# A change to a kernel

A Trainium2 kernel in raw Bass. Each change is traced through the code before it is run; then its result is given, and at the end why.

## The inputs

From the reference program:

~~~python
kernel_name = 'mk_conv_preact_d2_conv_nhwc64_2f6f09'
~~~

The reference program's inputs, by name, type and shape:

~~~text
x: float32 [1, 512, 512, 64]
L0_conv_sequence_mask: int32 [1, 512]
L0_conv_norm_w: float32 [64]
L0_conv_norm_b: float32 [64]
L0_conv_left_w: float32 [64, 64]
L0_conv_left_b: float32 [64]
L0_conv_right_w: float32 [64, 64]
L0_conv_right_b: float32 [64]
L0_conv_lgate_w: float32 [64, 64]
L0_conv_lgate_b: float32 [64]
L0_conv_rgate_w: float32 [64, 64]
L0_conv_rgate_b: float32 [64]
L0_conv_ogate_w: float32 [64, 64]
L0_conv_ogate_b: float32 [64]
L0_conv_onorm_w: float32 [64]
L0_conv_onorm_b: float32 [64]
L0_conv_out_w: float32 [64, 64]
L0_conv_out_b: float32 [64]
L1_conv_w_real: float32 [64, 64, 12, 12]
L1_conv_w_imag: float32 [64, 64, 12, 12]
~~~

## The kernel

This version passes the check below. Parts that the changes do not touch are left out, as marked.

~~~python
from contextlib import ExitStack
import numpy as np
import concourse.bass as bass
from concourse import mybir
F32 = mybir.dt.float32
F32R = mybir.dt.float32r
I32 = mybir.dt.int32
ALU = mybir.AluOpType
ACT = mybir.ActivationFunctionType
AX = mybir.AxisListType
P = 128
L = 512
C = 64
G = 32
CG = C // G
MODES = 12
M2 = 2 * MODES
TOK = L * L
TR = 8
NT = L // TR
UN = TR // 2
WT = L // P
# ... lines 23 to 30 stand in the diff
TG = 4
GW = RG * H
BG = 4
RING = 4
UB = 2 * BG
UNITS = L // 2
NBLK = UNITS // UB
LEAD = 16
def host_tables():
    pos = np.arange(L)[:, None] * np.arange(MODES)[None, :] * (2 * np.pi / L)
# ... lines 41 to 43 left out
    by_slot = fourier.reshape(P // RG, WS, M2)
    basis_rows = np.einsum("rs,ptm->rptsm", row, by_slot).reshape(P, WS, RG * M2).astype(np.float32)
# ... lines 46 to 48 left out
    inverse_columns = np.zeros((RG, P // RG, WS, RG, P // RG), np.float32)
    for r in range(RG):
        inverse_columns[r, :M2, :, r, :] = inverse.reshape(M2, P // RG, WS).transpose(0, 2, 1)
    pick = np.zeros((P, P), np.float32)
    pick[:4] = np.tile(np.kron(np.eye(2), np.ones((1, C))), (2, 1))
    half = np.arange(P) // C
    same = (half[:, None] == half[None, :]).astype(np.float32)
    centre = (np.eye(P) - same / C).astype(np.float32)
    group = np.arange(C) // CG
    pair = (group[:, None] == group[None, :]).astype(np.float32) / CG
    return {
# ... lines 60 to 64 left out
        "t_inverse_columns": inverse_columns.reshape(P, WS, P),
# ... lines 66 to 68 left out
class Tools:
    def __init__(self, nc, ctx, phase):
        self.nc, self.ctx, self.phase = nc, ctx, phase
    def sb(self, name, shape, dt=F32):
        return self.ctx.enter_context(self.nc.sbuf_tensor(f"{self.phase}_{name}", shape, dt))
    def ps(self, name, shape):
        n = int(np.prod(shape[1:]))
        banks = -(-n // 512)
        whole = self.ctx.enter_context(self.nc.psum_tensor(f"{self.phase}_{name}_ps", [shape[0], banks * 512], F32))
        view = whole[:, 0:n]
        if len(shape) == 2:
            return view
        names = "abcd"[:len(shape) - 1]
        return view.rearrange(f"p ({' '.join(names)}) -> p {' '.join(names)}", **dict(zip(names, shape[1:])))
    def sem(self, name):
        return self.ctx.enter_context(self.nc.semaphore(f"{self.phase}_{name}"))
def chained(eng, sem, start=0):
    n = [start]
    def link(instruction):
        n[0] += 1
        instruction.then_inc(sem, 1)
        eng.wait_ge(sem, n[0])
    return link
# ... lines 92 to 105 stand in the diff
        ones_set = t.sem("ones_set")
        chunk_done = t.sem("chunk_done")
# ... lines 108 to 114 stand in the diff
        w_raw_bd = t.sb("w_raw_bd", [P, 5, P])
        w_full = t.sb("w_full", [P, 3, P])
        nw = t.sb("nw", [P, 1])
        nb = t.sb("nb", [P, 1])
        bias_in = t.sb("bias_in", [P, 5])
        centre = t.sb("centre", [P, P])
        onw = t.sb("onw", [P, 1])
        onb = t.sb("onb", [P, 1])
        out_b = t.sb("out_b", [P, 1])
        ow_bd = t.sb("ow_bd", [P, P])
# ... lines 125 to 133 left out
        rstd = t.sb("rstd", [P, G])
        scale = t.sb("scale", [P, G])
        shift = t.sb("shift", [P, G])
        root = t.sb("root", [P, G])
# ... lines 138 to 152 left out
        for i, n in enumerate(names):
            for h in range(2):
                loads.append((w_raw[h * C:(h + 1) * C, i, :], ins[f"L0_conv_{n}_w"]))
        for h in range(2):
            rows = slice(h * C, (h + 1) * C)
            def col(v):
                return v.rearrange("(c o) -> c o", o=1)
            loads.append((nw[rows, :], col(ins["L0_conv_norm_w"])))
            loads.append((nb[rows, :], col(ins["L0_conv_norm_b"])))
            loads.append((onw[rows, :], col(ins["L0_conv_onorm_w"])))
            loads.append((ow[rows, :], ins["L0_conv_out_w"]))
            loads.append((onb[rows, :], col(ins["L0_conv_onorm_b"])))
            loads.append((out_b[rows, :], col(ins["L0_conv_out_b"])))
            for i, n in enumerate(names):
                loads.append((bias_in[rows, i:i + 1], col(ins[f"L0_conv_{n}_b"])))
        loads.append((keep.basis_rows[:, :, :], tab["t_basis_rows"]))
        loads.append((pick[:, :], tab["t_pick"]))
        loads.append((mask_col[:, :], ins["L0_conv_sequence_mask"].rearrange("a (p t) -> (a p) t", t=WT)))
        loads.append((mask_row[:, :], ins["L0_conv_sequence_mask"]))
        loads.append((centre[:, :], tab["t_centre"]))
        loads.append((keep.ident[:, :], tab["t_ident"]))
        loads.append((keep.basis[:, :, :], tab["t_basis"]))
        loads.append((keep.pair[:, :], tab["t_pair"]))
# ... lines 176 to 187 stand in the diff
            pool.memset(ow_bd[:, :], 0.0).then_inc(pool_set, 1)
            pool.memset(keep.eps[:, :], EPS).then_inc(pool_set, 1)
            pool.memset(w_full[:, :, :], 0.0).then_inc(pool_set, 1)
            pool.memset(keep.w2_bd[:, :], 0.0).then_inc(pool_set, 1)
            pool.memset(ones_row[:, :], 1.0).then_inc(pool_set, 1)
            pool.memset(keep.ones[:, :], 1.0).then_inc(pool_set, 1)
            pool.memset(ones[:, :], 1.0 / P).then_inc(ones_set, 1)
        @block.scalar
        def _(act):
# ... lines 197 to 201 left out
        def _(pe):
            pe.wait_ge(loaded, DMA * len(loads))
            pe.wait_ge(scaled_ready, 1)
            pe.matmul(w_ps[:, :, :], centre[:, :], w_scaled[:, :, :], start=True, stop=True)
            pe.matmul(ow_ps[:, :], centre[:, :], ow_scaled[:, :], start=True, stop=True)
            pe.wait_ge(raw_ready, 1)
            for i in range(5):
                pe.matmul(b_ps[:, i:i + 1], w_raw_bd[:, i, :], nb[:, :], start=True, stop=True)
            pe.wait_ge(pool_set, 7)
            pe.matmul(c_ps[:, :], ow_bd[:, :], onb[:, :], start=True, stop=True)
            pe.wait_ge(row_ready, 1)
# ... lines 213 to 234 stand in the diff
            dve.tensor_scalar(w_scaled[:, :, :], w_raw[:, :, :], nw[:, 0:1], None, ALU.mult).then_inc(scaled_ready, 1)
            for h in range(2):
                rows = slice(h * C, (h + 1) * C)
                dve.tensor_copy(ow_bd[rows, h * C:(h + 1) * C], ow[rows, :])
                last = dve.tensor_copy(w_raw_bd[rows, :, h * C:(h + 1) * C], w_raw[rows, :, :])
            last.then_inc(raw_ready, 1)
            dve.tensor_copy(keep.pick[:, :], pick[:, :])
            dve.tensor_copy(maskf_row[:, :], mask_row[:, :]).then_inc(row_ready, 1)
            link(dve.tensor_copy(maskf_col[:, :], mask_col[:, :]))
            dve.tensor_tensor(keep.mask_sq[:, :], maskf_col[:, :], maskf_col[:, :], ALU.mult)
            dve.wait_ge(products, 1)
            for h in range(2):
                rows = slice(h * C, (h + 1) * C)
                dve.tensor_copy(w_full[rows, 2, h * C:(h + 1) * C], w_ps[rows, 4, :])
                dve.tensor_copy(keep.w2_bd[rows, h * C:(h + 1) * C], ow_ps[rows, :])
            for h in range(2):
                rows = slice(h * C, (h + 1) * C)
                dve.tensor_copy(w_full[:, 0, rows], w_ps[:, 2 * h, :])
                dve.tensor_copy(w_full[:, 1, rows], w_ps[:, 2 * h + 1, :])
                dve.tensor_tensor(keep.b_val[rows, :], b_ps[rows, 2 * h:2 * h + 1], bias_in[rows, 2 * h:2 * h + 1], ALU.add)
                dve.tensor_tensor(keep.b_gate[rows, :], b_ps[rows, 2 * h + 1:2 * h + 2],
                                  bias_in[rows, 2 * h + 1:2 * h + 2], ALU.add)
            dve.tensor_tensor(keep.b_out[:, :], b_ps[:, 4:5], bias_in[:, 4:5], ALU.add)
            dve.tensor_tensor(keep.c_col[:, :], c_ps[:, :], out_b[:, :], ALU.add)
            link(dve.tensor_copy(mask_wide[:, :], m_ps[:, :]))
            for i, (w_high, w_low) in enumerate((keep.w_val, keep.w_gate, keep.w_og)):
                link(dve.tensor_copy(w_high[:, :], w_full[:, i, :]))
                dve.tensor_tensor(w_low[:, :], w_full[:, i, :], w_high[:, :], ALU.subtract)
# ... lines 263 to 281 stand in the diff
            dve.tensor_copy(keep.gn_scale[:, :].rearrange("p (g e) -> p g e", e=CG),
                            scale[:, :].unsqueeze(2).to_broadcast([P, G, CG]))
            link(dve.scalar_tensor_tensor(out=shift[:, :], in0=mean0[:, :], scalar=-1.0, in1=scale[:, :],
                                          op0=ALU.mult, op1=ALU.mult))
            dve.tensor_copy(keep.gn_shift[:, :].rearrange("p (g e) -> p g e", e=CG),
                            shift[:, :].unsqueeze(2).to_broadcast([P, G, CG]))
# ... lines 288 to 294 stand in the diff
        low = [t.sb(f"low{k}", [P, L], F32R) for k in range(2)]
        sig = [t.sb(f"sig{k}", [P, 2 * L]) for k in range(2)]
        stats = [t.sb(f"stats{k}", [P, BG * WS // 2, 6]) for k in range(2)]
        half_var = [t.sb(f"half_var{k}", [P, BG * WS]) for k in range(2)]
        three_halves = t.sb("three_halves", [P, BG * WS])
        halved = t.sb("halved", [P, BG * WS], I32)
        guess = [t.sb(f"guess{k}", [P, BG * WS]) for k in range(2)]
        guess_sq = t.sb("guess_sq", [P, BG * WS])
        prod = t.sb("prod", [P, BG * WS])
        rest = t.sb("rest", [P, BG * WS])
# ... lines 305 to 309 left out
        x_loaded = [t.sem(f"x_loaded{k}") for k in range(RING)]
        lr_stored = [t.sem(f"lr_stored{k}") for k in range(RING)]
        g_stored = [t.sem(f"g_stored{k}") for k in range(RING)]
# ... lines 313 to 329 left out
        x_v = x.rearrange("a h w c -> (a h w c)").rearrange("(n g p f) -> n p g f", g=BG, p=P, f=WS * C)
        lr_v = lr_d.rearrange("s e (n r) j -> n s e (r j)", r=RG)
        g_v = gate_d.rearrange("e d (n r) j -> n (e d) (r j)", r=RG)
        block = ctx.enter_context(nc.Block())
        def units(eng, lead, slot):
            for u in range(-lead, 2 * UB * RING):
                slot(u, u % (UB * RING), 0)
            with eng.Fori(2, UNITS // (UB * RING) - 1) as j:
                for u in range(UB * RING):
                    slot(UB * RING * j + u, u, j)
            for u in range(UNITS - UB * RING, UNITS):
                slot(u, u % (UB * RING), UNITS // (UB * RING) - 1)
# ... lines 342 to 345 left out
        def at_least(eng, sem, value):
            if not (is_int(value) and value <= 0):
                eng.wait_ge(sem, value)
        def tile(m):
            m = m % (UB * RING)
            return xb[m // UB][:, m % UB // 2, WS // 2 * (m % 2):WS // 2 * (m % 2) + WS // 2, :]
        def tokens(m):
            m = m % UB
            return slice(WS // 2 * m, WS // 2 * m + WS // 2)
        def blocks_before(n, m, j, ahead):
            if is_int(n):
                return (n + ahead) // UB
            return RING * j + (m + ahead) // UB
        def rounds_before(n, m, j, ahead, size):
            if is_int(n):
                return (n + ahead) // size
            return (UB * RING // size) * j + (m + ahead) // size
        @block.sync
# ... lines 364 to 371 stand in the diff
                    group = rounds_before(n, m, j, 0, 2)
                    sp.wait_ge(gated, n + 1)
                    sp.dma_start(lr_v[group], lr[b][:, :, :]).then_inc(lr_stored[b], DMA)
                    sp.wait_ge(g_done, n + 1)
                    sp.dma_start(g_v[group], gout[b][:, :]).then_inc(g_stored[b], DMA)
                if m % UB == UB - 2:
                    k = blocks_before(n, m, j, 0) + RING
                    if not (is_int(k) and k >= NBLK):
                        sp.wait_ge(turned, n + 2)
                        load(k, m // UB)
            units(sp, 0, slot)
            for b in range(RING):
                sp.wait_ge(lr_stored[b], DMA * (L // RG // RING))
                sp.wait_ge(g_stored[b], DMA * (L // RG // RING))
        @block.gpsimd
        def _(pool):
            def shift(n, m):
                pool.wait_ge(scaled, n + 1)
                pool.tensor_tensor(tile(m), tile(m), keep.gn_shift[:, :].unsqueeze(1).to_broadcast([P, WS // 2, C]),
                                   ALU.add).then_inc(shifted, 1)
            def newton(k, b, step):
                done = 12 * k + 4 * step
                pool.wait_ge(small, 3 * k + 3)
                at_least(pool, root_step, done)
                pool.tensor_tensor(guess_sq[:, :], guess[b][:, :], guess[b][:, :], ALU.mult).then_inc(root_step, 1)
                pool.wait_ge(root_step, done + 1)
                pool.tensor_tensor(prod[:, :], guess_sq[:, :], half_var[b][:, :], ALU.mult).then_inc(root_step, 1)
                pool.wait_ge(root_step, done + 2)
                pool.tensor_tensor(rest[:, :], three_halves[:, :], prod[:, :], ALU.subtract).then_inc(root_step, 1)
                pool.wait_ge(root_step, done + 3)
                pool.tensor_tensor(guess[b][:, :], rest[:, :], guess[b][:, :], ALU.mult).then_inc(root_step, 1)
            def normalise(n, m, k):
                pool.wait_ge(root_step, 12 * k + 12)
                pool.wait_ge(measured, n + 1)
                root = guess[m // UB % 2][:, tokens(m)].unsqueeze(2).to_broadcast([P, WS // 2, C])
                pool.tensor_tensor(tile(m), tile(m), root, ALU.mult).then_inc(xn_ready, 1)
            def slot(n, m, j):
# ... lines 409 to 412 left out
                if (m + 5) % UB < 3:
                    if inside(n + 5):
                        newton(blocks_before(n, m, j, 5), (m + 5) // UB % 2, (m + 5) % UB)
# ... lines 416 to 419 left out
        def _(pe):
            def transposes(n, m):
                pe.wait_ge(xn_ready, n + 1)
                at_least(pe, low_ready, n - 1)
                for i in range(RG):
                    pair = tile(m)[:, 2 * i:2 * i + 2, :].rearrange("p t c -> p (t c)")
                    last = pe.transpose(x_ps[m % 2][:, i:L:RG], pair, keep.ident[:, :])
                last.then_inc(turned, 1)
            def product(bank, w, m, rows):
                w_high, w_low = w
                pe.matmul(bank, w_high[rows, :], high[m % 2][rows, :], start=True, stop=False)
                pe.matmul(bank, w_high[rows, :], low[m % 2][rows, :], start=False, stop=False)
                return pe.matmul(bank, w_low[rows, :], high[m % 2][rows, :], start=False, stop=True)
            def both(bank, w, m):
                w_high, w_low = w
                halves = [(bank[:, L * e:L * e + L], slice(C * e, C * e + C)) for e in range(2)]
                for out, rows in halves:
                    pe.matmul(out, w_high[rows, :], high[m % 2][rows, :], start=True, stop=False)
                for out, rows in halves:
                    pe.matmul(out, w_high[rows, :], low[m % 2][rows, :], start=False, stop=False)
                for out, rows in halves:
                    last = pe.matmul(out, w_low[rows, :], high[m % 2][rows, :], start=False, stop=True)
                return last
            def slot(n, m, j):
                if inside(n + 1):
                    transposes(n + 1, m + 1)
                if inside(n):
                    pe.wait_ge(high_ready, n + 1)
                    pe.wait_ge(low_ready, n + 1)
                    at_least(pe, sig_ready, n)
                    both(g_ps, keep.w_gate, m).then_inc(gates_in, 1)
                    at_least(pe, g_done, n)
                    product(o_ps[:, :], keep.w_og, m, slice(0, P)).then_inc(o_in, 1)
                    at_least(pe, gated, n)
# ... lines 454 to 456 left out
        def _(act):
            def copy_turned(n, m):
                act.wait_ge(turned, n + 1)
                at_least(act, vals_in, n - 1)
                act.activation(high[m % 2][:, :], x_ps[m % 2][:, :], ACT.Copy).then_inc(high_ready, 1)
            def sigmoid(n, m):
                act.wait_ge(gates_in, n + 1)
                at_least(act, gated, n - 1)
                act.activation(sig[m % 2][:, :], g_ps[:, :], ACT.Sigmoid, bias=keep.b_gate[:, 0:1]).then_inc(sig_ready, 1)
            def gate(n, m, j):
                act.wait_ge(o_in, n + 1)
                if m % 2 == 0:
                    at_least(act, g_stored[m // 2 % RING], DMA * rounds_before(n, m, j, 0, 2 * RING))
                out = gout[m // 2 % RING][:, :].rearrange("p (q u) -> p q u", u=2 * RG)
# ... lines 471 to 473 left out
                if inside(n + 1):
                    copy_turned(n + 1, m + 1)
                if inside(n):
                    sigmoid(n, m)
                    gate(n, m, j)
            units(act, 1, slot)
        @block.vector
        def _(dve):
            dve.tensor_copy(scale_ps[:, :], keep.gn_scale[:, :]).then_inc(scale_set, 1)
# ... lines 483 to 489 stand in the diff
                dve.wait_ge(shifted, n + 1)
                if m % UB == 0:
                    at_least(dve, small, 3 * k - 5)
                for i in range(RG):
                    last = dve.bn_stats(stats[m // UB % 2][:, RG * (m % UB) + i, :],
                                        tile(m)[:, 2 * i:2 * i + 2, :].rearrange("p t c -> p c t"))
                last.then_inc(measured, 1)
            def first_guess(n, k, b):
                dve.wait_ge(measured, n + 1)
                if not (is_int(k) and k < 2):
                    dve.wait_ge(xn_ready, UB * k - UB)
                spread = stats[b][:, :, 2:6:3]
                half = half_var[b][:, :].rearrange("p (t e) -> p t e", e=2)
                dve.tensor_scalar(half, spread, 0.5 / C, 0.5 * EPS, ALU.mult, ALU.add).then_inc(small, 1)
# ... lines 504 to 507 left out
                dve.tensor_scalar(guess[b][:, :].bitcast(I32), halved[:, :], -1, 0x5EF759DF, ALU.mult,
                                  ALU.add).then_inc(small, 1)
            def low_part(n, m):
                dve.wait_ge(high_ready, n + 1)
                at_least(dve, vals_in, n - 1)
                dve.tensor_tensor(low[m % 2][:, :], x_ps[m % 2][:, :], high[m % 2][:, :], ALU.subtract).then_inc(low_ready, 1)
            def value(n, m, j):
                dve.wait_ge(sig_ready, n + 1)
                dve.wait_ge(vals_in, n + 1)
                if m % 2 == 0:
                    at_least(dve, lr_stored[m // 2 % RING], DMA * rounds_before(n, m, j, 0, 2 * RING))
                out = lr[m // 2 % RING][:, :, :].rearrange("p e (q u) -> p (e q) u", u=2 * RG)
                dve.scalar_tensor_tensor(out=out[:, :, RG * (m % 2):RG * (m % 2) + RG],
# ... lines 521 to 523 left out
                                         op0=ALU.add, op1=ALU.mult).then_inc(gated, 1)
            def slot(n, m, j):
                if inside(n + 1):
                    low_part(n + 1, m + 1)
                if inside(n + 16):
                    scale(n + 16, m + 16, rounds_before(n, m, j, 16, UB * RING))
                if inside(n + 13):
                    measure(n + 13, m + 13, blocks_before(n, m, j, 13))
                    if (m + 13) % UB == UB - 1:
                        first_guess(n + 13, blocks_before(n, m, j, 13), (m + 13) // UB % 2)
# ... lines 534 to 536 left out
def contract(nc, lr_d, mixed_d, scale_d, keep):
    with ExitStack() as ctx:
        t = Tools(nc, ctx, "ct")
# ... lines 540 to 547 left out
        total = t.sb("total", [P, 2, WT, H])
# ... lines 549 to 569 left out
        side_v = lr_d.rearrange("(s d) e (p t) j -> s d p e (t j)", s=2, t=WT)
# ... lines 571 to 573 left out
        def channels(eng, body):
            for n in range(2):
                body(n, n, 0)
            with eng.Fori(1, C // 2 - 1) as j:
# ... lines 578 to 611 left out
        def _(pe):
            def body(n, b, j):
# ... lines 614 to 617 left out
                for i in range(WT):
# ... lines 619 to 621 left out
                    for k in range(WT):
# ... lines 623 to 626 left out
                        last = pe.matmul(bank, low, l_hi[b][:, :, k, :], start=False, stop=(k == WT - 1))
                    last.then_inc(summed, 1)
            channels(pe, body)
        @block.scalar
        def _(act):
            def high(n, b, j):
# ... lines 633 to 635 left out
                for k in range(WT):
                    last = act.activation(l_hi[b][:, :, k, :], lt[b][:, :, k, :], ACT.Copy, scale=keep.mask_sq[:, k:k + 1])
                last.then_inc(l_high, 1)
# ... lines 639 to 659 left out
        def _(pool):
            pool.memset(total[:, :, :, :], 0.0).then_inc(totals_set, 1)
            pool.memset(total_sq[:, :, :, :], 0.0).then_inc(totals_set, 1)
            pool.wait_ge(totals_set, 2)
            def body(n, b, j):
# ... lines 665 to 667 left out
                pool.tensor_tensor(total_sq[:, :, :, :], total_sq[:, :, :, :], om_sq[:, :, :, :],
                                   ALU.add).then_inc(total_sq_done, 1)
            channels(pool, body)
        @block.vector
        def _(dve):
            def low(n, b, j):
# ... lines 674 to 677 left out
                for k in range(WT):
                    last = dve.scalar_tensor_tensor(out=l_lo[b][:, :, k, :], in0=lt[b][:, :, k, :],
                                                    scalar=keep.mask_sq[:, k:k + 1], in1=l_hi[b][:, :, k, :],
                                                    op0=ALU.mult, op1=ALU.subtract)
                last.then_inc(l_low, 1)
                dve.wait_ge(r_loaded[b], DMA * j + DMA)
                dve.wait_ge(r_high, n + 1)
                dve.tensor_tensor(r_lo[b][:, :, :, :], rt[b][:, :, :, :], r_hi[b][:, :, :, :],
                                  ALU.subtract).then_inc(r_low, 1)
            low(0, 0, 0)
            dve.wait_ge(totals_set, 1)
            def body(n, b, j):
# ... lines 690 to 701 left out
                dve.tensor_tensor(total[:, :, :, :], total[:, :, :, :], om[b][:, :, :, :],
                                  ALU.add).then_inc(total_done, 1)
            channels(dve, body)
            link = chained(dve, step)
            dve.wait_ge(total_done, C)
            mean, var, mask, high, low = [v[:, :, :, :].rearrange("p e t j -> p (e t j)")
                                          for v in (total, total_sq, keep.mask_row, r_hi[0], r_lo[0])]
            link(dve.scalar_tensor_tensor(out=mean, in0=mean, scalar=1.0 / C ** 2, in1=mean, op0=ALU.mult, op1=ALU.mult))
            dve.wait_ge(total_sq_done, C)
            link(dve.scalar_tensor_tensor(out=var, in0=var, scalar=1.0 / C, in1=mean, op0=ALU.mult, op1=ALU.subtract))
            link(dve.scalar_tensor_tensor(out=var, in0=var, scalar=0.0, in1=mask, op0=ALU.max, op1=ALU.mult))
            dve.tensor_tensor(var, var, mask, ALU.mult).then_inc(root_in, 1)
            dve.wait_ge(root_ready, 1)
            link(dve.reciprocal(mean, var))
            link(dve.tensor_tensor(mean, mean, mask, ALU.mult))
# ... lines 717 to 719 left out
            dve.tensor_tensor(low, mean, high, ALU.subtract).then_inc(scale_split, 1)
def finish_layer0(nc, x, mixed_d, gate_d, scale_d, x1_d, fourier_d, keep):
    MR, XR = 4, 4
    HW = GW // 2
    HALVES = 2 * GROUPS
    TH = 2 * TG
    LOOP = TH * XR
    with ExitStack() as ctx:
        t = Tools(nc, ctx, "fi")
        xt = [t.sb(f"x{b}", [P, TG, WS, C]) for b in range(XR)]
# ... lines 730 to 736 left out
        square = t.sb("square", [P, WS, C])
        square_sum = t.sb("square_sum", [P, WS, C])
# ... lines 739 to 745 left out
        x_loaded = [t.sem(f"x_loaded{b}") for b in range(XR)]
# ... lines 747 to 767 left out
        x_v = x.rearrange("a h w c -> (a h w c)").rearrange("(n g p f) -> n p g f", g=TG, p=P, f=WS * C)
        x1_v = x1_d.rearrange("h w c -> (h w c)").rearrange("(n g p f) -> n p g f", g=TG, p=P, f=WS * C)
        m_v = mixed_d.rearrange("e d (n r) j -> n (e d) (r j)", r=2 * RG)
        g_v = gate_d.rearrange("e d (n r) j -> n (e d) (r j)", r=2 * RG)
# ... lines 772 to 774 left out
        def halves(eng, lead, slot):
            for u in range(-lead, LOOP):
                slot(u, u, 0)
            with eng.Fori(1, HALVES // LOOP - 1) as j:
# ... lines 779 to 786 left out
        def at_least(eng, sem, value):
            if not (is_int(value) and value <= 0):
                eng.wait_ge(sem, value)
        def part(m, j, ahead, size):
            return (LOOP // size) * j + (m + ahead) // size
        @block.sync
        def _(sp):
# ... lines 794 to 799 left out
            def load_x(k, b):
                sp.dma_start(xt[b][:, :, :, :].rearrange("p g t c -> p g (t c)"), x_v[k]).then_inc(x_loaded[b], DMA)
# ... lines 802 to 811 left out
            def slot(n, m, j):
                if m % 2 == 0 and ahead_of(n, 4, HALVES) and not (is_int(n) and n < 0):
                    c = part(m, j, 4, 2)
                    sp.wait_ge(s_rounded, c - 1)
                    load_scale(c, m // 2 % 2)
                if m % 4 == 3 and ahead_of(n, 4 * MR, HALVES):
                    c = part(m, j, 0, 4)
# ... lines 819 to 822 left out
                if m % TH == 4 and ahead_of(n, 2 * TH, HALVES):
                    k = part(m, j, 2 * TH, TH)
                    b = (m // TH + 2) % XR
                    if not (is_int(k) and k < XR):
                        sp.wait_ge(x1_stored[b], DMA * part(m, j, 2 * TH, LOOP))
# ... lines 828 to 830 left out
        def _(pe):
            def spread(n, m, j):
                if m % 2 == 0:
                    pe.wait_ge(s_rounded, part(m, j, 0, 2) + 1)
# ... lines 835 to 840 left out
            def turn(g, b):
                pe.wait_ge(y_gated, 2 * g + 2)
                at_least(pe, x1_ready, g)
                for u in range(2 * RG):
                    last = pe.transpose(z_ps[:, P * u:P * u + P], gated[b][:, u:GW:2 * RG], keep.ident[:, :])
                last.then_inc(z_ready, 1)
            def transform(k, b, piece):
                if piece == 0:
                    pe.wait_ge(x1_ready, TG * k + TG)
                    at_least(pe, f_copied, k)
                for s in (2 * piece, 2 * piece + 1):
                    last = pe.matmul(f_ps, keep.basis_rows[:, s, :], xt[b][:, :, s, :], start=(s == 0), stop=(s == WS - 1))
                if piece == TH - 1:
                    last.then_inc(f_ready, 1)
            def slot(n, m, j):
                if ahead_of(n, 1, HALVES):
                    project_out(n + 1, m + 1)
                if ahead_of(n, 3, HALVES):
                    spread(n + 3, m + 3, j)
                if m % 2 == 0 and ahead_of(n, -2, HALVES):
                    turn(part(m, j, -2, 2), (m // 2 - 1) % 2)
                if ahead_of(n, -TH - 2, HALVES):
                    transform(part(m, j, -TH - 2, TH), (m - TH - 2) // TH % XR, (m - 2) % TH)
            pe.wait_ge(s_cleared, 2)
            halves(pe, 3, slot)
            pe.wait_ge(sum_done, GROUPS)
            for h in range(2):
                last = pe.matmul(sum_ps, keep.ones[:, :], square_sum[:, 8 * h:8 * h + 8, :], start=(h == 0), stop=(h == 1))
            last.then_inc(ss_done, 1)
        @block.scalar
        def _(act):
# ... lines 872 to 876 left out
            def slot(n, m, j):
                if m % 2 == 0 and ahead_of(n, 4, HALVES) and not (is_int(n) and n < 0):
                    round_scale(part(m, j, 4, 2), m // 2 % 2, part(m, j, 4, 4))
                if m % 2 == 1 and ahead_of(n, -3, HALVES):
                    g = part(m, j, -3, 2)
                    act.wait_ge(x1_ready, g + 1)
                    at_least(act, sum_done, g)
                    at = (m - 3) // 2
                    act.activation(square[:, :, :], xt[at // TG % XR][:, at % TG, :, :], ACT.Square).then_inc(squared, 1)
                if m % TH == 2 and ahead_of(n, -2 * TH - 2, HALVES):
                    k = part(m, j, -2 * TH - 2, TH)
# ... lines 888 to 890 left out
                    at_least(act, f_stored[b], RG * DMA * part(m, j, -2 * TH - 2, 2 * TH))
# ... lines 892 to 905 left out
            for b in range(2):
                act.wait_ge(f_stored[b], RG * DMA * (GROUPS // TG // 2))
        @block.gpsimd
        def _(pool):
# ... lines 910 to 912 left out
            def slot(n, m, j):
                if m % 2 == 1 and ahead_of(n, -3, HALVES):
                    g = part(m, j, -3, 2)
                    pool.wait_ge(squared, g + 1)
                    at_least(pool, sum_done, g)
                    pool.tensor_tensor(square_sum[:, :, :], square_sum[:, :, :], square[:, :, :], ALU.add).then_inc(sum_done, 1)
            halves(pool, 0, slot)
        @block.vector
        def _(dve):
            def scale(n, m, j):
                if m % 4 == 0:
                    dve.wait_ge(m_loaded[m // 4 % MR], DMA * part(m, j, 0, 4 * MR) + DMA)
                dve.wait_ge(s_ready, n + 1)
                at_least(dve, y_ready, n - 1)
                dve.tensor_tensor(scaled[m % 2][:, :], mt[m // 4 % MR][:, m % 4, :], s_ps[m % 2], ALU.mult).then_inc(m_scaled, 1)
            def gate(n, m, j):
                if m % 4 == 0:
                    dve.wait_ge(g_loaded[m // 4 % MR], DMA * part(m, j, 0, 4 * MR) + DMA)
                dve.wait_ge(y_ready, n + 1)
                if m % 2 == 0:
                    at_least(dve, z_ready, part(m, j, -2, 2))
                dve.scalar_tensor_tensor(out=gated[m // 2 % 2][:, HW * (m % 2):HW * (m % 2) + HW], in0=y_ps[m % 2],
                                         scalar=keep.c_col[:, 0:1], in1=gt[m // 4 % MR][:, m % 4, :],
                                         op0=ALU.add, op1=ALU.mult).then_inc(y_gated, 1)
            def add_x(g, at, j):
                if at % TG == 0:
                    dve.wait_ge(x_loaded[at // TG % XR], DMA * part(2 * at, j, 0, LOOP) + DMA)
                dve.wait_ge(z_ready, g + 1)
                here = xt[at // TG % XR][:, at % TG, :, :].rearrange("p t c -> p (t c)")
                dve.tensor_tensor(here, z_ps, here, ALU.add).then_inc(x1_ready, 1)
            def slot(n, m, j):
# ... lines 944 to 947 left out
                if m % 2 == 1 and ahead_of(n, -3, HALVES):
                    add_x(part(m, j, -3, 2), (m - 3) // 2, j)
            halves(dve, 2, slot)
            link = chained(dve, step)
            dve.wait_ge(ss_done, 1)
            link(dve.tensor_reduce(row_sum[:, :], sum_ps.rearrange("m (r c) -> m c r", c=C), AX.X, ALU.add))
            link(dve.tensor_tensor(row_sum[:, :], row_sum[:, :], keep.ident[0:C, 0:C], ALU.mult))
            link(dve.tensor_reduce(keep.sum_sq[:, :], row_sum[:, :], AX.X, ALU.add))
def layer1(nc, fourier_d, x1_d, w_real, w_imag, inverse_rows, inverse_columns, out, keep):
    NM = MODES
    NG = 4
    GR = L // NG
    GP = P // NG
    NTG = GROUPS // TG
    XR = 5
    CB = L // GR
    with ExitStack() as ctx:
        t = Tools(nc, ctx, "la")
        early = t.sb("early", [P, M2 * WT * C + C * MODES * MODES])
        rows = early[:, 0:M2 * WT * C].rearrange("p (m r c) -> p m r c", r=WT, c=C)
# ... lines 968 to 981 left out
        inv_cols = t.sb("inv_cols", [P, WS, P])
        col = t.sb("col", [P, GR, C])
        span = TG * WS * C
# ... lines 985 to 1013 left out
        x_v = x1_d.rearrange("h w c -> (h w c)").rearrange("(n g p f) -> n p g f", g=TG, p=P, f=WS * C)
        o_v = out.rearrange("a h w c -> (a h w c)").rearrange("(n g p f) -> n p g f", g=TG, p=P, f=WS * C)
# ... lines 1016 to 1018 left out
        def fill_spectrum(copy, a):
            for g in range(NG):
                at = GP * g + 8 * a
                last = copy(spectrum[GP * g:GP * g + M2, :, at:at + 8], q_ps[a].rearrange("m n o -> m o n"))
            return last
# ... lines 1024 to 1026 left out
        def _(sp):
# ... lines 1028 to 1032 left out
            for n in range(2):
                sp.dma_start(by_group(xt[n]), x_v[n]).then_inc(loaded[n], DMA)
            sp.wait_ge(z_ready, 1)
            for n in range(2, XR):
                sp.dma_start(by_group(xt[n]), x_v[n]).then_inc(loaded[n], DMA)
            for n in range(NTG):
                b = n % XR
                sp.wait_ge(y_done, WS // 2 * n + WS // 2)
                sp.dma_start(o_v[n], by_group(xt[b])).then_inc(stored[b], DMA)
                if 1 <= n <= NTG - XR:
                    b = (n - 1) % XR
                    sp.wait_ge(stored[b], DMA * ((n - 1) // XR + 1))
                    sp.dma_start(by_group(xt[b]), x_v[n - 1 + XR]).then_inc(loaded[b], DMA)
# ... lines 1046 to 1051 left out
        def _(pe):
            pe.wait_ge(f_loaded, DMA)
            for n in range(M2):
                for k in range(WT):
                    last = pe.matmul(f_ps[n // NM][:, M2 * (n % NM):M2 * (n % NM) + M2],
                                     rows[:, n, k, :],
                                     keep.basis[:, k, :], start=(k == 0), stop=(k == WT - 1))
            last.then_inc(f_ready, 1)
# ... lines 1060 to 1064 left out
            for n in range(NM):
                for m in range(NM):
                    last = pe.matmul(z_ps[:, n * NM + m, :], w[:, :, m, n], xm[:, n * NM + m, :],
                                     start=True, stop=True)
            last.then_inc(z_ready, 1)
            pe.wait_ge(q_in, 1)
            for n in range(M2):
                last = pe.transpose(q_ps[n // 8][:, n % 8, :], q[:, n, :], keep.ident[0:C, 0:C])
            last.then_inc(q_ready, 1)
# ... lines 1074 to 1076 left out
            for i in range(C // CB):
                if i >= 4:
                    pe.wait_ge(col_dve if i % 2 == 0 else col_act, (i - 4) // 2 + 1)
                for o in range(CB):
                    last = pe.matmul(ps[i % 4][:, GR * o:GR * o + GR], spectrum[:, CB * i + o, :], inv_rows[:, :],
                                     start=True, stop=True)
                last.then_inc(col_ready, 1)
            pe.wait_ge(col_dve, C // CB // 2)
            pe.wait_ge(col_act, C // CB // 2)
            for n in range(NTG):
                for s in range(WS):
                    if s % 2 == 0 and WS // 2 * n + s // 2 >= 8:
                        pe.wait_ge(y_done, WS // 2 * n + s // 2 - 7)
                    bank = ps[s // 2].rearrange("p (g t c) -> p g t c", g=TG, c=C)
                    last = pe.matmul(bank[:, :, s % 2, :], inv_cols[:, s, :], col[:, TG * n:TG * n + TG, :],
                                     start=True, stop=True)
                    if s % 2 == 1:
                        last.then_inc(y_ready, 1)
# ... lines 1095 to 1107 left out
        def _(dve):
            link = chained(dve, step)
            dve.wait_ge(f_ready, 1)
            for a in range(2):
                last = dve.tensor_copy(four[:, NM * a:NM * a + NM, :].rearrange("p n m -> p (n m)"), f_ps[a])
            link(last)
            dve.tensor_tensor(xr[:, :, :], four[:, 0:NM, 0:NM], four[:, NM:M2, NM:M2], ALU.subtract)
            dve.tensor_tensor(xi[:, :, :], four[:, 0:NM, NM:M2], four[:, NM:M2, 0:NM], ALU.add)
            dve.tensor_scalar(mean_in[:, :], four[:, 0, 0:1], 1.0 / TOK, None, ALU.mult)
            dve.tensor_scalar(sq_in[:, :], keep.sum_sq[:, :], 1.0 / TOK, None, ALU.mult).then_inc(sums_in, 1)
            dve.wait_ge(sums_ready, 1)
            link(dve.tensor_copy(sums[:, :], s_ps[:, 0:2]))
            link(dve.tensor_tensor(v[:, 0:1], sums[:, 0:1], sums[:, 0:1], ALU.mult))
            link(dve.tensor_tensor(v[:, 1:2], sums[:, 1:2], v[:, 0:1], ALU.subtract))
            dve.tensor_scalar(v[:, 5:6], v[:, 1:2], 0.0, EPS, ALU.max, ALU.add).then_inc(root_in, 1)
            link(dve.tensor_scalar(v[:, 2:3], sums[:, 0:1], float(TOK), None, ALU.mult))
            dve.wait_ge(root_ready, 1)
            link(dve.reciprocal(v[:, 3:4], root[:, :]))
            link(dve.tensor_tensor(xr[:, 0, 0:1], xr[:, 0, 0:1], v[:, 2:3], ALU.subtract))
            link(dve.tensor_scalar(v[:, 4:5], v[:, 3:4], -1.0, None, ALU.mult))
            xr_f = xr[:, :, :].rearrange("p n m -> p (n m)")
            xi_f = xi[:, :, :].rearrange("p n m -> p (n m)")
            dve.tensor_scalar(xm[0:C, :, 0], xr_f, v[:, 3:4], None, ALU.mult)
            dve.tensor_scalar(xm[0:C, :, 1], xi_f, v[:, 4:5], None, ALU.mult)
            dve.tensor_scalar(xm[C:P, :, 0], xi_f, v[:, 3:4], None, ALU.mult)
            dve.tensor_scalar(xm[C:P, :, 1], xr_f, v[:, 3:4], None, ALU.mult).then_inc(x_ready, 1)
            dve.wait_ge(z_ready, 1)
            link(dve.tensor_copy(z[:, :, :], z_ps[:, :, :]))
# ... lines 1136 to 1138 left out
            dve.tensor_scalar(q[:, 0:NM, NM:M2], zi, -1.0, None, ALU.mult)
            dve.tensor_scalar(q[:, NM:M2, 0:NM], zi, -1.0, None, ALU.mult)
            dve.tensor_scalar(q[:, NM:M2, NM:M2], zr, -1.0, None, ALU.mult).then_inc(q_in, 1)
# ... lines 1142 to 1148 left out
            for n in range(NTG):
                dve.wait_ge(loaded[n % XR], DMA * (n // XR) + DMA)
                for s in range(WS // 2):
                    dve.wait_ge(y_ready, WS // 2 * n + s + 1)
                    two = by_group(xt[n % XR])[:, :, 2 * C * s:2 * C * s + 2 * C]
                    dve.tensor_tensor(two, ps[s].rearrange("p (g f) -> p g f", g=TG), two, ALU.add).then_inc(y_done, 1)
class Keep:
    pass
def program(nc, ins, tab, out):
    x = ins["x"]
    lr_d = nc.dram_tensor("lr_d", [2 * C, 2, L, H], F32, kind="Internal").ap()
    mixed_d = nc.dram_tensor("mixed_d", [2, C, L, H], F32, kind="Internal").ap()
    gate_d = nc.dram_tensor("gate_d", [2, C, L, H], F32, kind="Internal").ap()
    x1_d = nc.dram_tensor("x1_d", [L, L, C], F32, kind="Internal").ap()
    fourier_d = nc.dram_tensor("fourier_d", [GROUPS, M2, RG, C], F32, kind="Internal").ap()
    scale_d = nc.dram_tensor("scale_d", [2, 2, L, H], F32, kind="Internal").ap()
    with ExitStack() as ctx:
        t = Tools(nc, ctx, "keep")
# ... lines 1167 to 1171 left out
        with ExitStack() as layer0:
            t = Tools(nc, layer0, "layer0")
            k.gn_scale = t.sb("gn_scale", [P, C])
            k.gn_shift = t.sb("gn_shift", [P, C])
            k.w_val = [t.sb(f"w_val_{part}", [P, P], F32R) for part in ("high", "low")]
            k.w_gate = [t.sb(f"w_gate_{part}", [P, P], F32R) for part in ("high", "low")]
            k.w_og = [t.sb(f"w_og_{part}", [P, P], F32R) for part in ("high", "low")]
            k.b_val = t.sb("b_val", [P, 1])
            k.b_gate = t.sb("b_gate", [P, 1])
            k.b_out = t.sb("b_out", [P, 1])
            k.w2_bd = t.sb("w2_bd", [P, P])
            k.c_col = t.sb("c_col", [P, 1])
            k.eps = t.sb("eps", [P, 1])
            k.pick = t.sb("pick", [P, P], F32R)
            k.basis_rows = t.sb("basis_rows", [P, WS, RG * M2])
# ... lines 1187 to 1194 stand in the diff
               tab["t_inverse_columns"], out, k)
def kernel(**inputs):
    import concourse.bacc as bacc
    from concourse.bass_utils import run_bass_kernel_spmd
    nc = bacc.Bacc("TRN2", target_bir_lowering=False, num_devices=1)
    arrays, ins, tab = {}, {}, {}
    for name, value in inputs.items():
        a = np.ascontiguousarray(value)
        arrays[f"in_{name}"] = a
        ins[name] = nc.dram_tensor(f"in_{name}", a.shape, mybir.dt.from_np(a.dtype), kind="ExternalInput").ap()
    for name, a in host_tables().items():
        a = np.ascontiguousarray(a)
        arrays[name] = a
        tab[name] = nc.dram_tensor(name, a.shape, mybir.dt.from_np(a.dtype), kind="ExternalInput").ap()
    out = nc.dram_tensor("out_0", (1, L, L, C), F32, kind="ExternalOutput").ap()
    program(nc, ins, tab, out)
    r = run_bass_kernel_spmd(nc, [arrays], core_ids=[0])
    return r.results[0]["out_0"]
~~~

## The check

Each version is built for the chip and then run in the instruction-level simulator with its race detector on. The run must end, and the outputs must be finite and agree with the reference within bounds. A version can fail by a data race, a semaphore race, a deadlock, NaN or inf, wrong values, a read of memory that it has not written, or a refusal by the build. The simulator fills memory that was never written with NaN and refuses most reads of bytes that still belong to an earlier tile. The race detector takes semaphore waits and drains, with what follows from them, as order. Queue order serves between TensorE's matmuls and transposes, except in the row-tile case below; on another engine it does not order a compute instruction's write after an earlier compute instruction's read, whatever the distance. It also counts as data races, when nothing orders them, two engines on one PSUM bank and 32-partition quadrant, reads included; two matmuls from different row tiles of one tiling mode into one bank and quadrant; and two Pool instructions in which different Q7 cores both read or both write the same 16 partitions, the cores being counted from each operand's start partition. A wait on an engine's compute instruction covers its earlier compute instructions. Most reads of SBUF or PSUM bytes last written under another tensor's name are refused, padding included.

## Change 1, to the kernel above

~~~diff
--- before.py
+++ after.py
@@ -23,8 +23,11 @@
 H = L // 2
 EPS = 1e-5
 DMA = 16
-STATS_T = 128
+STATS_T = 256
 NCHUNK = TOK // (P * STATS_T)
+STATS_ORDER = list(range(1, NCHUNK)) + [0]
+SPLIT = 4
+SLOTS = SPLIT + NCHUNK - 2
 RG = 4
 WS = L * RG // P
 GROUPS = L // RG
@@ -92,14 +95,17 @@
 def prepare(nc, x, ins, tab, keep):
     with ExitStack() as ctx:
         t = Tools(nc, ctx, "pr")
-        xc = [t.sb(f"x{b}", [P, STATS_T, C]) for b in range(2)]
-        stats = t.sb("stats", [P, G, NCHUNK, 6])
-        part = t.sb("part", [P, G, 2])
+        spare = t.sb("spare", [P, STATS_T, C])
+        xc = [spare[:, :, :], keep.ring[:, :, :, :, :].rearrange("p k g t c -> p (k g t) c")]
+        stats = t.sb("stats", [P, G, 6 * SLOTS])
+        dev = t.sb("dev", [P, G, 2 * SLOTS])
+        dev_sq = t.sb("dev_sq", [P, G, 2 * SLOTS])
+        halves_sum = t.sb("halves_sum", [P, G])
+        wholes_sum = t.sb("wholes_sum", [P, G])
+        inner_sum = t.sb("inner_sum", [P, G])
+        total = t.sb("total", [P, G])
         mean0 = t.sb("mean0", [P, G])
         var0 = t.sb("var0", [P, G])
-        dev = t.sb("dev", [P, G])
-        sq = t.sb("sq", [P, G])
-        spread = t.sb("spread", [P, G])
         ones = t.sb("ones", [P, P])
         mean_ps = t.ps("mean", [P, 256])
         x_loaded = [t.sem(f"x_loaded{b}") for b in range(2)]
@@ -108,7 +114,7 @@
         mean_ready = t.sem("mean_ready")
         var_ready = t.sem("var_ready")
         spread_ready = t.sem("spread_ready")
-        x_v = x.rearrange("a h w c -> (a h w c)").rearrange("(n p t c) -> n p t c", p=P, t=STATS_T, c=C)
+        x_v = x.rearrange("a h w c -> (a h w c)").rearrange("(n g p f) -> n p g f", n=NCHUNK, p=P, f=WS * C)
         names = ["left", "lgate", "right", "rgate", "ogate"]
         w_raw = t.sb("w_raw", [P, 5, C])
         w_scaled = t.sb("w_scaled", [P, 5, C])
@@ -176,12 +182,14 @@
         block = ctx.enter_context(nc.Block())
         @block.sync
         def _(sp):
-            for b in range(2):
-                sp.dma_start(xc[b][:, :, :], x_v[b]).then_inc(x_loaded[b], DMA)
-            with sp.Fori(1, NCHUNK // 2) as j:
-                for b in range(2):
-                    sp.wait_ge(chunk_done, 2 * j + b - 1)
-                    sp.dma_start(xc[b][:, :, :], x_v[2 * j + b]).then_inc(x_loaded[b], DMA)
+            for i, n in enumerate(STATS_ORDER):
+                if i >= 2:
+                    sp.wait_ge(chunk_done, i - 1)
+                for h in range(2):
+                    half = xc[i % 2][:, STATS_T // 2 * h:STATS_T // 2 * h + STATS_T // 2, :]
+                    rows = GROUPS // NCHUNK // 2
+                    sp.dma_start(half.rearrange("p (g t) c -> p g (t c)", t=WS),
+                                 x_v[n][:, rows * h:rows * h + rows, :]).then_inc(x_loaded[i % 2], DMA)
         @block.gpsimd
         def _(pool):
             pool.memset(w_raw_bd[:, :, :], 0.0).then_inc(pool_set, 1)
@@ -213,22 +221,29 @@
             pe.matmul(m_ps[:, :], ones_row[:, :], maskf_row[:, :], start=True, stop=True).then_inc(products, 1)
             pe.wait_ge(ones_set, 1)
             pe.wait_ge(spread_ready, 1)
-            pe.matmul(mean_ps[:, 0:G], ones[:, :], dev[:, :], start=True, stop=True).then_inc(mean_ready, 1)
+            pe.matmul(mean_ps[:, 0:G], ones[:, :], total[:, :], start=True, stop=True).then_inc(mean_ready, 1)
             pe.wait_ge(spread_ready, 2)
-            pe.matmul(mean_ps[:, G:2 * G], ones[:, :], spread[:, :], start=True, stop=True).then_inc(var_ready, 1)
+            pe.matmul(mean_ps[:, G:2 * G], ones[:, :], total[:, :], start=True, stop=True).then_inc(var_ready, 1)
         @block.vector
         def _(dve):
             link = chained(dve, step)
-            def statistics(n, b, j):
-                dve.wait_ge(x_loaded[b], DMA * j + DMA)
-                for g in range(G):
-                    last = dve.bn_stats(stats[:, g, n, :], xc[b][:, :, CG * g:CG * g + CG])
+            def statistics(i):
+                b, done = i % 2, 2 * DMA * (i // 2)
+                if i in (0, NCHUNK - 1):
+                    for h in range(2):
+                        dve.wait_ge(x_loaded[b], done + DMA * h + DMA)
+                        at = 6 * (h if i == 0 else 2 + h)
+                        tok = slice(STATS_T // 2 * h, STATS_T // 2 * h + STATS_T // 2)
+                        for g in range(G):
+                            last = dve.bn_stats(stats[:, g, at:at + 6], xc[b][:, tok, CG * g:CG * g + CG])
+                else:
+                    dve.wait_ge(x_loaded[b], done + 2 * DMA)
+                    at = 6 * (SPLIT + i - 1)
+                    for g in range(G):
+                        last = dve.bn_stats(stats[:, g, at:at + 6], xc[b][:, :, CG * g:CG * g + CG])
                 last.then_inc(chunk_done, 1)
-            def chunks(first, end):
-                with dve.Fori(first, end) as j:
-                    for b in range(2):
-                        statistics(2 * j + b, b, j)
-            chunks(0, NCHUNK // 4)
+            for i in range(2):
+                statistics(i)
             dve.wait_ge(loaded, DMA * len(loads))
             dve.wait_ge(pool_set, 7)
             dve.tensor_scalar(ow_scaled[:, :], ow[:, :], onw[:, 0:1], None, ALU.mult)
@@ -263,19 +278,27 @@
             by_parity = mask_wide[:, :].rearrange("p (j e) -> p e j", e=2)
             for k in range(WT):
                 dve.tensor_scalar(keep.mask_row[:, :, k, :], by_parity, maskf_col[:, k:k + 1], None, ALU.mult)
-            chunks(NCHUNK // 4, NCHUNK // 2)
+            for i in range(2, NCHUNK):
+                statistics(i)
             dve.wait_ge(chunk_done, NCHUNK)
-            for g in range(G):
-                last = dve.bn_aggr(part[:, g, :], stats[:, g, :, :].rearrange("p n s -> p (n s)"))
-            link(last)
-            dve.tensor_copy(dev[:, :], part[:, :, 0]).then_inc(spread_ready, 1)
+            means = stats[:, :, 1:6 * SLOTS:3]
+            inner = stats[:, :, 2:6 * SLOTS:3]
+            def weighted_sum(values):
+                dve.tensor_reduce(halves_sum[:, :], values[:, :, 0:2 * SPLIT], AX.X, ALU.add)
+                link(dve.tensor_reduce(wholes_sum[:, :], values[:, :, 2 * SPLIT:2 * SLOTS], AX.X, ALU.add))
+                return dve.scalar_tensor_tensor(out=total[:, :], in0=wholes_sum[:, :], scalar=2.0, in1=halves_sum[:, :],
+                                                op0=ALU.mult, op1=ALU.add)
+            weighted_sum(means).then_inc(spread_ready, 1)
+            dve.tensor_reduce(inner_sum[:, :], inner, AX.X, ALU.add)
             dve.wait_ge(mean_ready, 1)
-            link(dve.tensor_copy(mean0[:, :], mean_ps[:, 0:G]))
-            link(dve.tensor_tensor(sq[:, :], part[:, :, 0], mean0[:, :], ALU.subtract))
-            link(dve.tensor_tensor(spread[:, :], sq[:, :], sq[:, :], ALU.mult))
-            dve.tensor_tensor(spread[:, :], spread[:, :], part[:, :, 1], ALU.add).then_inc(spread_ready, 1)
+            link(dve.tensor_scalar(mean0[:, :], mean_ps[:, 0:G], 1.0 / (2 * STATS_T * NCHUNK // P), None, ALU.mult))
+            link(dve.tensor_tensor(dev[:, :, :], means, mean0[:, :].unsqueeze(2).to_broadcast([P, G, 2 * SLOTS]), ALU.subtract))
+            link(dve.tensor_tensor(dev_sq[:, :, :], dev[:, :, :], dev[:, :, :], ALU.mult))
+            link(weighted_sum(dev_sq[:, :, :]))
+            dve.scalar_tensor_tensor(out=total[:, :], in0=total[:, :], scalar=float(P), in1=inner_sum[:, :],
+                                     op0=ALU.mult, op1=ALU.add).then_inc(spread_ready, 1)
             dve.wait_ge(var_ready, 1)
-            link(dve.tensor_copy(var0[:, :], mean_ps[:, G:2 * G]))
+            link(dve.tensor_scalar(var0[:, :], mean_ps[:, G:2 * G], 1.0 / (CG * STATS_T * NCHUNK), None, ALU.mult))
             dve.tensor_scalar(rstd[:, :], var0[:, :], EPS, None, ALU.add).then_inc(root_in, 1)
             dve.wait_ge(root_ready, 1)
             link(dve.reciprocal(scale[:, :], root[:, :]))
@@ -288,7 +311,7 @@
 def project(nc, x, lr_d, gate_d, keep):
     with ExitStack() as ctx:
         t = Tools(nc, ctx, "pj")
-        xb = [t.sb(f"x{k}", [P, BG, WS, C]) for k in range(RING)]
+        xb = [keep.ring[:, k, :, :, :] for k in range(RING)]
         lr = [t.sb(f"lr{k}", [P, 2, RG * H]) for k in range(RING)]
         gout = [t.sb(f"gout{k}", [P, RG * H]) for k in range(RING)]
         high = [t.sb(f"high{k}", [P, L], F32R) for k in range(2)]
@@ -364,8 +387,6 @@
         def _(sp):
             def load(k, b):
                 sp.dma_start(xb[b][:, :, :, :].rearrange("p g t c -> p g (t c)"), x_v[k]).then_inc(x_loaded[b], DMA)
-            for k in range(RING):
-                load(k, k)
             def slot(n, m, j):
                 if m % 2 == 1:
                     b = m // 2 % RING
@@ -483,7 +504,7 @@
             dve.wait_ge(scale_set, 1)
             def scale(n, m, k):
                 if m % UB == 0:
-                    dve.wait_ge(x_loaded[m // UB % RING], DMA * k + DMA)
+                    at_least(dve, x_loaded[m // UB % RING], DMA * k)
                 dve.tensor_tensor(tile(m), tile(m), scale_ps[:, :].unsqueeze(1).to_broadcast([P, WS // 2, C]),
                                   ALU.mult).then_inc(scaled, 1)
             def measure(n, m, k):
@@ -1187,8 +1208,10 @@
             k.ones = t.sb("ones", [P, C])
             k.mask_sq = t.sb("mask_sq", [P, WT])
             k.mask_row = t.sb("mask_row", [P, 2, WT, H])
-            prepare(nc, x, ins, tab, k)
-            project(nc, x, lr_d, gate_d, k)
+            with ExitStack() as front:
+                k.ring = Tools(nc, front, "front").sb("ring", [P, RING, BG, WS, C])
+                prepare(nc, x, ins, tab, k)
+                project(nc, x, lr_d, gate_d, k)
             contract(nc, lr_d, mixed_d, scale_d, k)
             finish_layer0(nc, x, mixed_d, gate_d, scale_d, x1_d, fourier_d, k)
         layer1(nc, fourier_d, x1_d, ins["L1_conv_w_real"], ins["L1_conv_w_imag"], tab["t_inverse_rows"],
~~~

### Trace

1. Hunks in order.
- Constants: STATS_T 128 to 256, so NCHUNK = 262144/(128·256) = 8. STATS_ORDER = [1,2,3,4,5,6,7,0], SPLIT = 4, SLOTS = 4+8-2 = 10.
- `prepare` buffers: `spare` is new, `xc[1]` becomes a view of `keep.ring`, and `stats`, `dev`, `dev_sq`, the three sums and `total` are new or reshaped.
- `x_v` in `prepare`: a group layout.
- SP loads: two half DMAs per chunk, both on `x_loaded[i % 2]`.
- PE: both matmuls read `total`.
- DVE: `statistics(i)` unrolled, with half waits for i = 0 and 7.
- DVE: `bn_aggr` replaced by a weighted reduction.
- `project`: `xb` are views of the ring, the first four loads are removed, and the `scale` wait falls by one DMA.
- `program`: `ring` is allocated around both phases.

2. Space and shapes. `ring` is 4·4·16·64·4 = 65536 bytes per partition, and `spare` is 256·64·4 = 65536. `prepare` now holds 131072 bytes of x, plus `stats` 32·60·4 = 7680 and `dev`/`dev_sq` 2560 each. The remaining printed buffers are a few KiB each (`mask_row` 8192, `basis_rows` 6144, the weights about 10 KiB). That leaves ample room below about 208 KiB. `project` holds the same ring size as before. The view `p (k g t) c` merges contiguous dims into 256 tokens, which matches STATS_T.

3. Does the load layout agree with `project`? `"(n g p f)"` with n = 8, p = 128, f = 1024 gives g = 16777216/(8·128·1024) = 16, so `x_v[0]` is groups 0 to 15. `rows` = 128/8/2 = 8; a half has 128 tokens, rearranged to [P,8,1024], equal to its source. Chunk 0 is at i = 7, and 7 % 2 = 1, so it goes to the ring. Ring slot k then holds groups 4k to 4k+3, which is block k of `project`'s `x_v`. Content is right and is written under the name `ring`.

4. Are the removed loads matched by waits? Block k in 0..3 is read with `at_least(dve, x_loaded[...], DMA * k)` at round 0, which is skipped. The first reload of a slot is block 4, adding 16 to that slot's new-phase semaphore; round 1 waits for 16. At a middle round, 3, three reloads give 48. The counts agree. The round-0 bytes were awaited on DVE in `prepare` by `done + DMA * h + DMA` at i = 7, h = 1: 96+32 = 128, the full count of `x_loaded[1]` after four chunks of two DMAs. No load of slot 0 precedes `turned`.

5. Buffer reuse in `prepare`. For i ≥ 2, `sp.wait_ge(chunk_done, i - 1)`. At i = 2 it needs 1, i.e. chunk i = 0 finished with `spare`. At i = 7 it needs 6, so i = 5 has finished with the ring. DVE increments once per chunk. i = 0 and 1 are processed before `loaded`, and 2 to 7 after; SP waits only on finished DVE work, so no cycle arises.

6. Now the load semaphore. SP issues at i = 0, without any wait between them, h = 0 and h = 1, each `.then_inc(x_loaded[i % 2], DMA)` on `x_loaded[0]`. DVE at i = 0, h = 0: `dve.wait_ge(x_loaded[b], done + DMA * h + DMA)` = 16. Which increments can make up 16? Up to 32 are outstanding, 16 from each DMA. The Trainium skill's page on DMA says that each SDMA engine posts its own +1 and that two DMAs in flight sharing a semaphore can let such a wait pass before the earlier one has fully landed. Nothing orders the second half's increments after the first half's: same queue is stated not to be completion order. So engines that have completed both halves can stand in for one that has completed neither.

7. What follows from that wait? `bn_stats(stats[:, g, 0:6], xc[0][:, 0:128, ...])` reads the first half directly. Its only wait is this ambiguous 16. The second wait, 32, is total and unambiguous. At i = 7 the same shape recurs: base 96, both halves issued together after `chunk_done` 6, and a wait of 112 with 128 outstanding. For i = 1 to 6 the wait is `done + 2 * DMA`, the complete total, and the next pair on that semaphore is issued only after that chunk is done, so those are sound. The passing code had one DMA per buffer per chunk, with the next on that semaphore issued only after `chunk_done`, so its wait had a single source.

8. Could the ambiguity be harmless because the DMAs are identical in size and queue? The same skill page refuses that: completion is not FIFO per issuing engine. The check names a wait that different increments can meet, and this is one on every schedule, since both increments are unordered with the wait at 16. The stale read would be a data race too, but it rests on that same wait.

9. Remaining arithmetic. `bn_stats` on a whole chunk sees 256·2 = 512 elements, 256 per parity; a half gives 128 per parity. Means are at offsets 1, 4, ..., 58 and inner sums at 2, 5, ..., 59, 20 each. Halves occupy slots 0 to 3, entries 0 to 7, and wholes slots 4 to 9, entries 8 to 19. Weights: 8·1 + 12·2 = 32 = 2·256·8/128, the divisor used. For the variance, the count per weight is 128, written `float(P)`, and the divisor is 2·256·8 = 4096 = 32·128. `project` divides the same fields by C = 64 elements per parity, so they are count times variance. Values agree.

10. Is the reduction ordered? `weighted_sum` links `wholes_sum`, which covers `halves_sum` before it. The second `weighted_sum` rewrites `halves_sum` and `total` after `mean_ready`, which follows PE's read and, through `spread_ready`, the earlier DVE reads. `inner_sum` precedes several linked waits before it is read. The final in-place `total` follows a `link`, and PE waits `spread_ready` 2. The `mean_ps` read at `mean0` is complete before that increment, so no bank conflict. This closes.

11. Weighing. Layout, counts, space, reduction and ring handover hold. The one fault is the partial wait on `x_loaded[0]` at 16 with two unordered DMAs outstanding, met by the very first statistics and repeated at 112 on `x_loaded[1]`. The forecast is a report of a semaphore race at the first half-chunk wait, with a data race on the same bytes as the lesser alternative.

Verdict before the run: it fails with a semaphore race (chance of passing: 14 in 100).

### Result

The version failed with a semaphore race.

~~~text
SemaphoreRace: DVE (I-152) waits for semaphore $100 pr_x_loaded0 >= 16, which can be met by SP (I-52) (incremented it to 16) and also by SP (I-53) (incremented it to 32): on hardware the wait may pass after either.
~~~

## Trying a fix

Step 6 found this: `pr_x_loaded0` >= 16 is DVE's wait I-152, and SP's I-52 and I-53, raising it to 16 and 32, are the two half loads. Step 7's 112 on `x_loaded[1]` needs the same cure: one semaphore per buffer and half.

~~~diff
--- before.py
+++ after.py
@@ -109,5 +109,5 @@
         ones = t.sb("ones", [P, P])
         mean_ps = t.ps("mean", [P, 256])
-        x_loaded = [t.sem(f"x_loaded{b}") for b in range(2)]
+        x_loaded = [[t.sem(f"x_loaded{b}_{h}") for h in range(2)] for b in range(2)]
         ones_set = t.sem("ones_set")
         chunk_done = t.sem("chunk_done")
@@ -190,5 +190,5 @@
                     rows = GROUPS // NCHUNK // 2
                     sp.dma_start(half.rearrange("p (g t) c -> p g (t c)", t=WS),
-                                 x_v[n][:, rows * h:rows * h + rows, :]).then_inc(x_loaded[i % 2], DMA)
+                                 x_v[n][:, rows * h:rows * h + rows, :]).then_inc(x_loaded[i % 2][h], DMA)
         @block.gpsimd
         def _(pool):
@@ -229,8 +229,8 @@
             link = chained(dve, step)
             def statistics(i):
-                b, done = i % 2, 2 * DMA * (i // 2)
+                b, landed = i % 2, DMA * (i // 2) + DMA
                 if i in (0, NCHUNK - 1):
                     for h in range(2):
-                        dve.wait_ge(x_loaded[b], done + DMA * h + DMA)
+                        dve.wait_ge(x_loaded[b][h], landed)
                         at = 6 * (h if i == 0 else 2 + h)
                         tok = slice(STATS_T // 2 * h, STATS_T // 2 * h + STATS_T // 2)
@@ -238,5 +238,6 @@
                             last = dve.bn_stats(stats[:, g, at:at + 6], xc[b][:, tok, CG * g:CG * g + CG])
                 else:
-                    dve.wait_ge(x_loaded[b], done + 2 * DMA)
+                    for h in range(2):
+                        dve.wait_ge(x_loaded[b][h], landed)
                     at = 6 * (SPLIT + i - 1)
                     for g in range(G):
~~~

Each semaphore has one outstanding DMA: its next is issued only after `chunk_done` covers the chunk whose waits counted the last. Counts are 16, 32, 48, 64 per half, and whole chunks wait for both halves. Two more semaphores live in `prepare`, and the buffers are unchanged. The remaining risk is a second fault in the reduction or the ring handover, or an unprinted use of `x_loaded`; the printed counts and orders support both, so a pass is likely. Chance of passing: 88 in 100.

The patched version passed the check.

The pass confirms the cure: a wait for a half now counts that half's DMA alone, and no order is added beyond the need. No overlap and no part of the change is given up; `prepare` holds two more semaphores. The chunks i = 0 and i = 7 were patched together, so no run tests either alone. The patched version was not run on a chip. No other printed place needs mending.

## Why change 1 failed

By the Trainium skill's DMA page, each engine adds its increments when its own share has landed, so a wait is sound only if every increment that it does not count is ordered after the wait or after the increments that it counts. Here the second half's increments were ordered after neither. Before the change each chunk was one DMA, and `chunk_done` held back the next on that buffer. A chip could be harmed: the same page reports stale reads on trn2 when two DMAs in flight shared one semaphore.

The trace in hindsight. The forecast was right, and step 6 decided it. One figure is wrong: step 7 gives 128 outstanding at i = 7, but 96 of those increments were already awaited by i = 5, so 32 are outstanding and 128 is the total; the conclusion does not change. The message confirms step 8's reading that one queue does not make the two halves complete in order. The fault at i = 7 was not reported by a run; it rests on the code. The patched version's pass bears out the closures on the ring handover, the removed loads, the reduced `scale` wait and the reweighted statistics, since it keeps them all. Step 2's space sum took part of its small buffers as an estimate, with ample margin.

To carry over. When one load is split into two DMAs on one semaphore and the consumer starts on the first part, check that each increment which a partial wait does not count is ordered after that wait or after the increments it counts. If both parts are to be in flight together, give each part its own semaphore.
